# Deeper software pipeline for the expert feed-forward phase: larger rings, whole-bank first layer, second layer two tiles behind, reordered vector-engine loop

A Trainium2 kernel in raw Bass, reviewed for correctness before it was run.

## The reference

~~~python
import numpy as np
import jax
import jax.numpy as jnp
def _softmax(x, axis=-1):
    return jax.nn.softmax(x, axis=axis)
def _gelu(x):
    return jax.nn.gelu(x, approximate=True)
def _silu(x):
    return jax.nn.silu(x)
def _sigmoid(x):
    return jax.nn.sigmoid(x)
def _layernorm(x, axis=-1, eps=1e-05):
    m = jnp.mean(x, axis=axis, keepdims=True)
    v = jnp.var(x, axis=axis, keepdims=True)
    return (x - m) / jnp.sqrt(v + eps)
def _scatter_add(tgt, idx, src, axis=0):
    return tgt.at[idx].add(src)
def _segment_sum(src, seg, n):
    return jax.ops.segment_sum(src, seg, n)
kernel_name = 'mk_adj_ffn_d1_adj_r2_e6e06a'
def setup_inputs(seed: int=0):
    np.random.seed(seed)
    _w = jnp.asarray
    def _rec_inputs():
        import jax
        import jax.numpy as jnp
        _gk = jax.random.key(seed)
        x = -0.0002928 + 1 * jax.random.normal(jax.random.fold_in(_gk, 1), (128, 64, 128), jnp.float32)
        _a = jax.random.bernoulli(jax.random.fold_in(_gk, 2), 0.125, (128, 64, 64))
        _a = jnp.logical_or(_a, jnp.swapaxes(_a, -1, -2))
        _a = jnp.logical_or(_a, jnp.eye(64, dtype=bool))
        _af = _a.astype(jnp.float32)
        _af = _af * jax.random.uniform(jax.random.fold_in(_gk, 3), (128, 64, 64), jnp.float32, 0.05, 1)
        adj = _af
        return (x, adj)
    x, adj = _rec_inputs()
    def _L0_gnn_setup():
        import jax, jax.numpy as jnp
        import numpy as np
        B, N, D, H = (8, 1024, 128, 512)
        RMS_EPS = 1e-06
        def _rmsnorm(h, w, eps=RMS_EPS):
            var = jnp.mean(jnp.square(h), axis=-1, keepdims=True)
            return h * jax.lax.rsqrt(var + eps) * w
        key = jax.random.key(seed)
        ks = jax.random.split(key, 5)
        x = jax.random.normal(ks[0], (B, N, D), dtype=jnp.float32)
        adjacency = jax.random.uniform(ks[1], (B, N, N), dtype=jnp.float32)
        epsilon = jnp.zeros((), dtype=jnp.float32)
        W1 = jax.random.normal(ks[2], (D, H), dtype=jnp.float32) * (1.0 / np.sqrt(D))
        b1 = jnp.zeros((H,), dtype=jnp.float32)
        rms_weight = jnp.ones((H,), dtype=jnp.float32)
        W2 = jax.random.normal(ks[3], (H, D), dtype=jnp.float32) * (1.0 / np.sqrt(H))
        b2 = jnp.zeros((D,), dtype=jnp.float32)
        return {'x': x, 'adjacency': adjacency, 'epsilon': epsilon, 'W1': W1, 'b1': b1, 'rms_weight': rms_weight, 'W2': W2, 'b2': b2}
    _L0_gnn_all = _L0_gnn_setup()
    _L0_gnn_in = {k: v for k, v in _L0_gnn_all.items() if k in ('epsilon', 'W1', 'b1', 'rms_weight', 'W2', 'b2')}
    del _L0_gnn_all
    def _L0_ffn_setup():
        import jax, jax.numpy as jnp
        import numpy as np
        TOP_K = 2
        key = jax.random.key(seed)
        ks = jax.random.split(key, 4)
        B, L, D, H, E = (8, 2048, 128, 512, 8)
        s = 0.02
        return {'x': jax.random.normal(ks[0], (B, L, D), jnp.float32), 'Wg': jax.random.normal(ks[1], (D, E), jnp.float32) * s, 'bg': jnp.zeros((E,), jnp.float32), 'W1': jax.random.normal(ks[2], (E, D, H), jnp.float32) * s, 'b1': jnp.zeros((E, H), jnp.float32), 'W2': jax.random.normal(ks[3], (E, H, D), jnp.float32) * s, 'b2': jnp.zeros((E, D), jnp.float32)}
    _L0_ffn_all = _L0_ffn_setup()
    _L0_ffn_in = {k: v for k, v in _L0_ffn_all.items() if k in ('Wg', 'bg', 'W1', 'b1', 'W2', 'b2')}
    del _L0_ffn_all
    return {'x': x, 'adj': adj, 'L0_gnn_epsilon': _L0_gnn_in['epsilon'], 'L0_gnn_W1': _L0_gnn_in['W1'], 'L0_gnn_b1': _L0_gnn_in['b1'], 'L0_gnn_rms_weight': _L0_gnn_in['rms_weight'], 'L0_gnn_W2': _L0_gnn_in['W2'], 'L0_gnn_b2': _L0_gnn_in['b2'], 'L0_ffn_Wg': _L0_ffn_in['Wg'], 'L0_ffn_bg': _L0_ffn_in['bg'], 'L0_ffn_W1': _L0_ffn_in['W1'], 'L0_ffn_b1': _L0_ffn_in['b1'], 'L0_ffn_W2': _L0_ffn_in['W2'], 'L0_ffn_b2': _L0_ffn_in['b2']}
def reference(x, adj, L0_gnn_epsilon, L0_gnn_W1, L0_gnn_b1, L0_gnn_rms_weight, L0_gnn_W2, L0_gnn_b2, L0_ffn_Wg, L0_ffn_bg, L0_ffn_W1, L0_ffn_b1, L0_ffn_W2, L0_ffn_b2):
    import jax
    import jax.numpy as jnp
    def _L0_gnn_ref(x, adjacency, epsilon, W1, b1, rms_weight, W2, b2):
        import jax, jax.numpy as jnp
        import numpy as np
        B, N, D, H = (8, 1024, 128, 512)
        RMS_EPS = 1e-06
        def _rmsnorm(h, w, eps=RMS_EPS):
            var = jnp.mean(jnp.square(h), axis=-1, keepdims=True)
            return h * jax.lax.rsqrt(var + eps) * w
        neighbor_sum = jnp.einsum('bnm,bmd->bnd', adjacency, x)
        agg = epsilon * x + neighbor_sum
        h = jnp.einsum('bnd,dh->bnh', agg, W1) + b1
        h = jax.nn.silu(_rmsnorm(h, rms_weight))
        out = jnp.einsum('bnh,hd->bnd', h, W2) + b2
        return out
    def _L0_ffn_ref(x, Wg, bg, W1, b1, W2, b2):
        import jax, jax.numpy as jnp
        import numpy as np
        TOP_K = 2
        B, L, D = x.shape
        E = W1.shape[0]
        xf = x.reshape(-1, D)
        gate_logits = xf @ Wg + bg
        top_w, top_i = jax.lax.top_k(gate_logits, TOP_K)
        top_w = jax.nn.softmax(top_w, axis=-1)
        w_dense = jnp.sum(jax.nn.one_hot(top_i, E, dtype=xf.dtype) * top_w[..., None], axis=1)
        out = jnp.zeros_like(xf)
        for e in range(E):
            h = jax.nn.gelu(xf @ W1[e] + b1[e], approximate=False)
            out = out + w_dense[:, e:e + 1] * (h @ W2[e] + b2[e])
        return out.reshape(B, L, D)
    x = x + _L0_gnn_ref(_layernorm(x, axis=-1), adj, L0_gnn_epsilon, L0_gnn_W1, L0_gnn_b1, L0_gnn_rms_weight, L0_gnn_W2, L0_gnn_b2)
    x = x + _L0_ffn_ref(_layernorm(x, axis=-1), L0_ffn_Wg, L0_ffn_bg, L0_ffn_W1, L0_ffn_b1, L0_ffn_W2, L0_ffn_b2)
    return x
_drawn_inputs = setup_inputs
def setup_inputs(seed=0):
    import zlib
    import numpy as np
    out = dict(_drawn_inputs(seed))
    spreads = {'L0_gnn_b1': (0.0, 0.295),
     'L0_gnn_rms_weight': (1.0, 0.2),
     'L0_gnn_b2': (0.0, 0.1),
     'L0_ffn_bg': (0.0, 0.1),
     'L0_ffn_b1': (0.0, 0.566),
     'L0_ffn_b2': (0.0, 0.1)}
    factors = {}
    for name, (base, spread) in spreads.items():
        noise = np.random.default_rng([zlib.crc32(name.encode()), seed]).standard_normal(out[name].shape)
        drawn = base * np.exp(spread * noise) if base else spread * noise
        out[name] = jnp.asarray(drawn.astype(out[name].dtype))
    for name, factor in factors.items():
        out[name] = (out[name] * factor).astype(out[name].dtype)
    return out
~~~

## The kernel before

This version passed the check below.

Parts that the change does not touch are left out, as marked.

~~~python
from contextlib import ExitStack
import numpy as np
import concourse.bass as bass
from concourse import mybir
F32 = mybir.dt.float32
BF16 = mybir.dt.bfloat16
I32 = mybir.dt.int32
U32 = mybir.dt.uint32
ALU = mybir.AluOpType
ACT = mybir.ActivationFunctionType
AX = mybir.AxisListType
P = 128
JT = 4
GROUP = JT * P
SLOTS = 128
TOP_K = 2
RING = 16
BLOCKS = 4
LN_EPS = 1e-5
RMS_EPS = 1e-6
EARLY_GROUPS = 12
SECOND_GROUPS = 4
STATS_FROM = 5
TOKEN, PLACE, WEIGHT, MEAN, RSTD, X2 = 0, 1, 2, 4, 5, 6
WID = X2 + P
FWD = WID + P
class Chain:
    def __init__(self, engine, sem):
        self.engine, self.sem, self.n = engine, sem, 0
    def link(self, instruction):
        self.n += 1
        instruction.then_inc(self.sem, 1)
        self.engine.wait_ge(self.sem, self.n)
def moe_gnn(nc, x, x_t, adj_t, epsilon, g_w1, g_b1, vectors, g_w2, g_b2, f_wg, f_bg, f_w1, f_w2, f_b2, out):
    T, D = out.shape
    H = g_w1.shape[1]
    E = f_wg.shape[1]
    NODES = 64
    C = H // P
    G = T // GROUP
    KE = TOP_K * E
    ZW = P + E
    PAY = X2 + ZW
    REGION = T + SLOTS
    DUMMY = E * REGION
    TILES = (T + E * (SLOTS - 1)) // SLOTS
    NT = TOP_K * TILES
    EARLY = (EARLY_GROUPS * GROUP - E * (SLOTS - 1)) // SLOTS
    SECONDS = (SECOND_GROUPS * GROUP - E * (SLOTS - 1)) // SLOTS
    BLOCK = 2 * C * P + C + P
    OB1, OB2, OW2 = C * P, C * P + C, C * P + C + P
    NV = vectors.shape[0]
    GRW, GB2, FB1 = 0, C, C + 1
    XT_RING, ADJ_RING = 4, 8
    AHEAD = 4
    assert EARLY >= RING + KE and D == P and C == 4 and G > 8 and SLOTS == P
    with ExitStack() as ctx:
        def sb(name, shape, dt=F32):
            return ctx.enter_context(nc.sbuf_tensor(name, shape, dt))
        def sem(name):
            return ctx.enter_context(nc.semaphore(name))
        rows = [nc.dram_tensor(f"dispatched_rows{k}", (DUMMY + SLOTS, WID), F32).ap() for k in range(TOP_K)]
        forwarded = nc.dram_tensor("forwarded_rows", (DUMMY + SLOTS, FWD), F32).ap()
        rrms_rows = nc.dram_tensor("rrms_rows", (2, GROUP), F32).ap()
        ident = sb("ident", [P, P])
        eps_ident = sb("eps_ident", [P, P])
        ones = sb("ones", [P, P])
        minus_ones = sb("minus_ones", [P, P])
        ones_bf = sb("ones_bf", [P, P], BF16)
        before = sb("before", [P, P], BF16)
        table_warm = sb("table_warm", [P, 1])
        neg_half = sb("neg_half", [P, 3 * JT])
        expert_no = sb("expert_no", [P, E])
        tile_no = sb("tile_no", [P, 1])
        region_base = sb("region_base", [P, KE])
        pad_rows = sb("pad_rows", [P, FWD])
        eps_col = sb("eps_col", [P, 1])
        bg_all = sb("bg_all", [P, E])
        w1b = sb("w1b", [P, H])
# ... lines 80 to 85 left out
        experts = sb("experts", [P, E * BLOCK])
        block_w = sb("block_w", [P, BLOCKS, OW2])
        spare = block_w[:].rearrange("p b w -> p (b w)")
        w1g = spare[:, 0:H]
        b1_row = spare[0:1, H:2 * H]
# ... lines 91 to 124 left out
        region_end = sb("region_end", [P, KE], I32)
        count_i = sb("count_i", [P, KE], I32)
        tiles_i = sb("tiles_i", [P, KE], I32)
        tiles_f = sb("tiles_f", [P, KE])
        zeros_e = sb("zeros_e", [P, E])
        tiles_cum = sb("tiles_cum", [P, KE])
        early_next = sb("early_next", [P, KE])
        taken_cum = sb("taken_cum", [P, KE])
        taken = sb("taken", [P, KE])
        taken_step = sb("taken_step", [P, KE])
        tile_first = sb("tile_first", [P, 1])
        first_row = sb("first_row", [P, TOP_K])
        skip = sb("skip", [P, KE])
        passed = sb("passed", [P, KE])
        skipped = sb("skipped", [P, KE])
        tile_expert = sb("tile_expert", [P, TOP_K])
        tile_row = sb("tile_row", [P, TOP_K])
        over = sb("over", [P, TOP_K])
        early_expert = sb("early_expert", [P, TOP_K], I32)
        early_row = sb("early_row", [P, TOP_K], I32)
        expert_tab = sb("expert_tab", [P, TOP_K], I32)
        row_tab = sb("row_tab", [P, TOP_K], I32)
        slot_rows = sb("slot_rows", [P, RING, FWD])
        slot_n = sb("slot_n", [P, AHEAD + 1, P])
        slot_t = sb("slot_t", [P, 2, SLOTS])
        gelu_t = sb("gelu_t", [P, 2, C, SLOTS])
        y_bias = sb("y_bias", [P, 2, P])
        rrms_all = slot_rows[:, 8:12, :].rearrange("p r w -> p (r w)")[:, 0:GROUP]
        ps = ctx.enter_context(nc.psum_tensor("ps", [P, 8, 512], F32))
        H_BANKS, X2_BANK, AGG_BANK, QR_BANK, SM_BANK = 3, 3, 5, 6, 7
        PR, TO = 64, 192
        SPREAD_FROM = 3
        LAST_GATE, LAST_RANKS, LAST_FIRSTS = 9, 9, 11
        SECONDS_FROM = 3
        TURN_BANK, Y_BANK, FH_BANKS = 5, X2_BANK, 3
        x_loaded = [sem(f"x_loaded{g}") for g in range(G)]
        adj_loaded = [sem(f"adj_loaded{g}") for g in range(G)]
        xt_loaded = [sem(f"xt_loaded{g}") for g in range(G)]
        w1_loaded = sem("w1_loaded")
        b1_loaded = sem("b1_loaded")
        eps_loaded = sem("eps_loaded")
        gate_loaded = sem("gate_loaded")
        w2_loaded = sem("w2_loaded")
        experts_loaded = sem("experts_loaded")
        pool_consts = sem("pool_consts")
        setup_pe = sem("setup_pe")
        setup_act = sem("setup_act")
        setup_dve = sem("setup_dve")
        eps_ready = sem("eps_ready")
        clear_chain = sem("clear_chain")
# ... lines 175 to 232 left out
        def live(g):
            return 0 <= g < G
        def after(engine, semaphore, value):
            if value >= 1:
                engine.wait_ge(semaphore, value)
# ... lines 238 to 243 left out
        def rrms_of(g, j):
            return powers[:, g - 1, 0, j:j + 1] if g else rrms0[:, j:j + 1]
        def expert_of(engine, i):
            if i < EARLY:
                place = early_expert[i:i + 1, 0:1]
# ... lines 249 to 267 left out
        def _(sp):
            def load_x(g):
                sp.dma_start(xs[:, cols(g), :], x[:, cols(g), :]).then_inc(x_loaded[g], 16)
            def load_adj(g):
                sp.dma_start(adj_in[:, g % ADJ_RING, :, :], adj_t[:, cols(g), :]).then_inc(adj_loaded[g], 16)
            def load_xt(g):
                sp.dma_start(xs_t[:, g % XT_RING, :],
# ... lines 275 to 310 left out
            sp.wait_ge(pool_consts, 5)
            sp.dma_start(rows[0][DUMMY:DUMMY + SLOTS, :], pad_rows[:, 0:WID]).then_inc(padded, 16)
            sp.dma_start(forwarded[DUMMY:DUMMY + SLOTS, :], pad_rows[:]).then_inc(padded, 16)
            def pad(g):
                end = sp.value_load(region_end[0:1, g:g + 1], min_val=0, max_val=DUMMY - SLOTS)
                if g < E:
                    sp.dma_start(rows[0][bass.ds(end, SLOTS), :], pad_rows[:, 0:WID]).then_inc(padded, 16)
                else:
                    sp.dma_start(forwarded[bass.ds(end, SLOTS), :], pad_rows[:]).then_inc(padded, 16)
            def load_slots(i):
                r = i % RING
                if i >= RING:
                    sp.wait_ge(added[r], 16 * (i // RING))
                first = row_of(sp, i)
                if i < TILES + SECONDS:
                    sp.dma_start(slot_rows[:, r, 0:WID],
                                 rows[i // TILES][bass.ds(first, SLOTS), :]).then_inc(slots_loaded[r], 16)
                else:
                    sp.dma_start(slot_rows[:, r, :],
                                 forwarded[bass.ds(first, SLOTS), :]).then_inc(slots_loaded[r], 16)
                return first
            def load_prior(i, first):
                sp.dma_start(slot_rows[:, i % RING, WID:FWD],
                             forwarded[bass.ds(first, SLOTS), WID:FWD]).then_inc(prior_loaded[i - TILES], 16)
            sp.wait_ge(early_table_ready, 1)
            sp.wait_ge(early_dispatched, 16 * JT * EARLY_GROUPS)
# ... lines 337 to 363 left out
            for i in range(TILES + SECONDS - RING, TILES):
                sp.wait_ge(added[i % RING], 16 * (i // RING + 1))
            for i in range(TILES, TILES + SECONDS, 2):
                load_slots(SECONDS + TILES + (i - TILES) // 2)
# ... lines 368 to 371 left out
            for r in range(RING):
                sp.wait_ge(added[r], 16 * len(range(r, NT, RING)))
        @block.gpsimd
        def _(pool):
# ... lines 376 to 409 left out
            def dispatch(g, j, k):
# ... lines 411 to 416 left out
                pool.indirect_dma_start(
                    rows[k], bass.IndirectOffsetOnAxis(row_idx[:, g, j * TOP_K + k:j * TOP_K + k + 1], 0),
                    payload[:, g * JT + j, 0:WID], None).then_inc(signal, 16)
            def second(n):
                dispatch(n // JT, n % JT, 1)
# ... lines 422 to 466 left out
        def _(pe):
            def bank(b, first, width):
                return ps[:, b, first:first + width]
            def busy(count):
                for _ in range(count):
                    pe.matmul(bank(SM_BANK, 0, P), ones[:], ones[:], start=True, stop=True)
            def setup_w1_t():
                pe.wait_ge(setup_dve, 1)
                for c in range(C):
                    mm = pe.transpose(bank(1, c * P, P), w1b[:, c * P:(c + 1) * P], ident[:])
                mm.then_inc(setup_pe, 1)
            def setup_quad():
                pe.wait_ge(setup_act, 1)
                for c in range(C):
                    mm = pe.matmul(bank(2, 0, P), w1b_t[:, c, :], w1b_t[:, c, :],
                                   start=(c == 0), stop=(c == C - 1))
                mm.then_inc(setup_pe, 1)
            def setup_turns():
                pe.wait_ge(gate_loaded, 32)
                pe.matmul(bank(4, 0, E), ones[:], wg[:], start=True, stop=True).then_inc(setup_pe, 1)
                pe.transpose(bank(3, 0, NV), vec_rows[:], ident[0:NV, 0:NV]).then_inc(setup_pe, 1)
            def setup_w2_t():
                pe.wait_ge(w2_loaded, 32)
                pe.wait_ge(setup_dve, 4)
                for c in range(C):
                    mm = pe.transpose(bank(3, c * P, P), w2e[:, c, 0:P], ident[:])
                mm.then_inc(setup_pe, 1)
            def setup_gate():
                pe.wait_ge(setup_act, 3)
                pe.wait_ge(setup_dve, 4)
                for c in range(C):
                    mm = pe.matmul(bank(4, c * E, E), w2_t[:, c, :], ident_wg[:, P:ZW], start=True, stop=True)
                mm.then_inc(setup_pe, 1)
            def aggregate(g):
                pe.wait_ge(xn_ready, g + 1)
                pe.wait_ge(adj_ready, g + 1)
                after(pe, agg_copied, g)
                for j in range(JT):
                    mm = pe.matmul(bank(AGG_BANK, j * P, P), xn[:, g % 3, j, :], adj_blocks[:, g % 4, j, :],
                                   start=True, stop=True)
                mm.then_inc(agg_done, 1)
            def quadratic(g):
                pe.wait_ge(agg_copied, g + 1)
# ... lines 510 to 515 left out
            def sum_squares(g):
                pe.wait_ge(prod_ready, g + 1)
                for j in range(JT):
                    mm = pe.transpose(bank(q_bank(g), j * P, P), prod[:, j * P:(j + 1) * P], ident[:])
                mm.then_inc(ms_done, 1)
            def spread(g):
                if g == 0:
# ... lines 523 to 525 left out
                for j in range(JT):
                    mm = pe.transpose(bank(QR_BANK, j * P, P), rrms_of(g, j).to_broadcast([P, P]), ident[:])
                mm.then_inc(spread_done, 1)
            def first_layer(s, chunks):
                pe.wait_ge(agg_r_ready, s + 1)
# ... lines 531 to 549 left out
            def prefix(g):
# ... lines 551 to 553 left out
                W = JT * KE
# ... lines 555 to 558 left out
                for j in range(JT):
                    mm = pe.matmul(bank(SM_BANK, TO, KE), ones_bf[:], ch[:, j * KE:(j + 1) * KE],
                                   start=(j == 0), stop=(j == JT - 1))
                mm.then_inc(prefix_done, 1)
            pe.wait_ge(pool_consts, 2)
            busy(1)
# ... lines 565 to 567 left out
            pe.wait_ge(w1_loaded, 16)
            pe.matmul(bank(0, 0, H), minus_ones[:], w1g, start=False, stop=True).then_inc(setup_pe, 1)
            busy(2)
            setup_w1_t()
# ... lines 572 to 583 left out
            for s in range(G):
# ... lines 585 to 591 left out
                pe.wait_ge(xt_biased, s + 1)
                after(pe, x2_ready, 2 * s)
                residual(s, 0)
                residual(s, 1)
                second_layer(s, 0)
                if s + 1 < SPREAD_FROM:
                    spread(s + 1)
                second_layer(s, 1)
                if s == 0:
                    aggregate(2)
                residual(s, 2)
                second_layer(s, 2)
                if live(s + 2):
                    quadratic(s + 2)
                residual(s, 3)
                second_layer(s, 3).then_inc(l2_done, 1)
                if live(s - 1):
                    prefix(s - 1)
                if live(s + 3):
                    aggregate(s + 3)
                if live(s + 2):
                    sum_squares(s + 2)
            def turn(i):
                pe.wait_ge(slots_normed, i + 1)
                after(pe, slots_copied, i - 1)
                pe.transpose(bank(TURN_BANK + i % 2, 0, P), slot_n[:, i % (AHEAD + 1), :], ident[:]).then_inc(slots_turned, 1)
            def layer1(i):
                pe.wait_ge(slots_copied, i + 1)
                pe.wait_ge(block_ready, i + 1)
                for c in range(C):
                    after(pe, gelu_ready, 2 * (2 * i + c // 2 - FH_BANKS + 1))
                    mm = pe.matmul(bank((2 * i + c // 2) % FH_BANKS, c % 2 * SLOTS, SLOTS),
                                   block_w[:, i % BLOCKS, c * P:(c + 1) * P], slot_t[:, i % 2, :],
                                   start=True, stop=True)
                    if c % 2:
                        mm.then_inc(fh_done, 1)
            def layer2(i):
                if i == EARLY:
                    pe.wait_ge(tables_ready, 1)
                at = expert_of(pe, i)
                pe.wait_ge(gelu_ready, C * i + C)
                after(pe, y_chain, i - 1)
                if i == 0:
                    pe.wait_ge(x2_ready, 2 * G)
                for c in range(C):
                    mm = pe.matmul(bank(Y_BANK + i % 2, 0, P), gelu_t[:, i % 2, c, :],
                                   experts[:, bass.ds(at + (OW2 + c * P), P)],
                                   start=(c == 0), stop=(c == C - 1))
                mm.then_inc(y_done, 1)
            pe.wait_ge(early_table_ready, 1)
            turn(0)
            turn(1)
            layer1(0)
            for i in range(1, NT):
                if i == LAST_RANKS:
                    prefix(G - 1)
                if i + 1 < NT:
                    turn(i + 1)
                layer1(i)
                layer2(i - 1)
            layer2(NT - 1)
        @block.scalar
        def _(act):
            act.dma_start(b1_row, g_b1).then_inc(b1_loaded, 16)
            act.dma_start(w1g, g_w1).then_inc(w1_loaded, 16)
            act.dma_start(eps_col[:], epsilon.to_broadcast([P, 1])).then_inc(eps_loaded, 16)
            act.wait_ge(pool_consts, 2)
            act.activation(table_warm[:], ones[:, 0:1], ACT.Silu)
            act.wait_ge(eps_loaded, 16)
            act.activation(eps_ident[:], ident[:], ACT.Identity, scale=eps_col[:, 0:1]).then_inc(eps_ready, 1)
            act.wait_ge(w1_loaded, 16)
            act.dma_start(wg[:], f_wg).then_inc(gate_loaded, 16)
            act.dma_start(vec_rows[:], vectors).then_inc(gate_loaded, 16)
            def turn_w1():
                act.wait_ge(setup_pe, 2)
                act.copy(spare[:, 3 * H:4 * H], ps[:, 1, :]).then_inc(setup_act, 1)
            def take_quad():
                act.wait_ge(setup_pe, 3)
                act.activation(quad[:], ps[:, 2, 0:P], ACT.Copy, scale=1.0 / H).then_inc(setup_act, 1)
            def turn_w2():
                act.wait_ge(setup_pe, 6)
                act.copy(spare[:, 4 * H:5 * H], ps[:, 3, :]).then_inc(setup_act, 1)
            def silu(s, c):
                act.wait_ge(h_done, C * s + c + 1)
                if c == 0:
                    after(act, l2_done, s)
                act.activation(hidden[:, c, :], ps[:, (C * s + c) % H_BANKS, :], ACT.Silu,
                               scale=vec_cols[:, GRW + c:GRW + c + 1]).then_inc(hidden_ready, 1)
            def bias_xt(g):
# ... lines 681 to 683 left out
            def take_x2(g):
                act.wait_ge(l2_done, g + 1)
                for h in range(2):
                    act.copy(payload[:, g * JT + h:(g + 1) * JT:2, X2:PAY],
                             ps[:, X2_BANK + h, 0:2 * ZW].rearrange("p (j w) -> p j w", j=2)).then_inc(x2_ready, 1)
            def tanh(g):
                act.wait_ge(gap_ready, g + 1)
                act.wait_ge(powers_ready, g + 1)
                act.copy(payload[:, cols(g), RSTD], powers[:, g + 1, 1, :]).then_inc(rstd_stored, 1)
                act.activation(half_tanh[:, cols(g)], gap[:, cols(g)], ACT.Tanh, scale=0.5).then_inc(tanh_ready, 1)
            def copy_agg(g):
# ... lines 695 to 698 left out
            def norm1(g):
                act.wait_ge(shift_ready, g + 1)
                after(act, xn_ready, g)
                after(act, agg_done, g - 2)
                for j in range(JT):
                    m = act.activation(xn[:, g % 3, j, :], xs[:, g * JT + j, :], ACT.Identity,
# ... lines 705 to 710 left out
            norm1(1)
            turn_w2()
            copy_agg(1)
            act.wait_ge(setup_dve, 4)
            bias_xt(0)
            for s in range(G):
                for c in range(C):
                    silu(s, c)
                if s == 0:
                    norm1(2)
                    copy_agg(2)
                if live(s + 3):
                    norm1(s + 3)
                if live(s + 1):
                    bias_xt(s + 1)
                if s == G - 1:
                    act.activation(table_warm[:], ones[:, 0:1], ACT.Gelu)
                if live(s - 1):
                    tanh(s - 1)
                take_x2(s)
                if live(s + 3):
                    copy_agg(s + 3)
            def copy_slots(i):
                act.wait_ge(slots_turned, i + 1)
                after(act, fh_done, 2 * (i - 1))
                act.copy(slot_t[:, i % 2, :], ps[:, TURN_BANK + i % 2, 0:SLOTS]).then_inc(slots_copied, 1)
            def gelu(i):
                after(act, y_done, i - 1)
                for c in range(C):
                    act.wait_ge(fh_done, 2 * i + c // 2 + 1)
                    act.activation(gelu_t[:, i % 2, c, :],
                                   ps[:, (2 * i + c // 2) % FH_BANKS, c % 2 * SLOTS:(c % 2 + 1) * SLOTS], ACT.Gelu,
                                   bias=block_w[:, i % BLOCKS, OB1 + c:OB1 + c + 1]).then_inc(gelu_ready, 1)
            copy_slots(0)
            for i in range(NT):
                if i == LAST_GATE:
                    tanh(G - 1)
                if i + 1 < NT:
                    copy_slots(i + 1)
                gelu(i)
        @block.vector
        def _(dve):
            ln1 = Chain(dve, ln1_chain)
            ln2 = Chain(dve, ln2_chain)
            gate = Chain(dve, gate_chain)
            ranks = Chain(dve, row_chain)
            setup = Chain(dve, setup_dve)
            squares = Chain(dve, ms_chain)
            def stats1_of(g):
                dve.wait_ge(x_loaded[g], 16)
                for j in range(JT):
                    m = dve.bn_stats(stats1[:, j, :], xs[:, g * JT + j, :])
                ln1.link(m)
                for j in range(JT):
                    m = dve.bn_aggr(mv1[:, g * JT + j, :], stats1[:, j, :])
                ln1.link(m)
                var = var1[:, cols(g)] if g < STATS_FROM else powers_in[:, g - STATS_FROM + 1, 2, :]
                dve.tensor_scalar(var, mv1[:, cols(g), 1], LN_EPS, None, ALU.add).then_inc(var1_ready, 1)
            def norm1(g):
                if g < STATS_FROM:
                    dve.wait_ge(rstd1_ready, g + 1)
                else:
                    dve.wait_ge(powers_ready, g - STATS_FROM + 1)
                after(dve, xn_ready, g - 1)
                dve.scalar_tensor_tensor(xn_shift[:, g % 2, :], mv1[:, cols(g), 0], -1.0, rstd1_of(g),
                                         ALU.mult, ALU.mult).then_inc(shift_ready, 1)
            def place_adj(g):
                dve.wait_ge(adj_loaded[g], 16)
                after(dve, agg_done, g - 3)
                for h in range(P // NODES):
                    half = slice(h * NODES, (h + 1) * NODES)
# ... lines 782 to 786 left out
            def product(g):
                dve.wait_ge(q_done, g + 1)
                after(dve, ms_done, g)
                dve.tensor_tensor(prod[:], agg[:, g % 3, :], ps[:, q_bank(g), :], ALU.mult).then_inc(prod_ready, 1)
            def mean_square(g):
                dve.wait_ge(ms_done, g + 1)
                squares.link(dve.tensor_reduce(sum_sq[:], ps[:, q_bank(g), :].rearrange("p (j d) -> p j d", j=JT),
                                               AX.X, ALU.add))
                dve.tensor_scalar(mean_sq_of(g), sum_sq[:], RMS_EPS, RMS_EPS,
                                  ALU.add, ALU.max).then_inc(ms_ready, 1)
            def scale_agg(g):
                after(dve, h_done, C * (g - 1))
# ... lines 799 to 802 left out
                else:
                    dve.wait_ge(rrms_spread, 16 * (g - SPREAD_FROM + 1))
                    dve.tensor_tensor(agg_r[:, g % 2, :].rearrange("p (j q) -> p j q", j=JT),
                                      agg[:, g % 3, :].rearrange("p (j q) -> p j q", j=JT),
                                      rrms_all.rearrange("p (q j) -> p j q", j=JT),
                                      ALU.mult).then_inc(agg_r_ready, 1)
            def stats2_of(g):
                dve.wait_ge(x2_ready, 2 * (g + 1))
                for j in range(JT):
                    m = dve.bn_stats(stats2[:, j, :], payload[:, g * JT + j, X2:X2 + P])
                ln2.link(m)
            def moments2_of(g):
                mine = payload[:, cols(g), :]
                for j in range(JT):
                    m = dve.bn_aggr(payload[:, g * JT + j, MEAN:RSTD + 1], stats2[:, j, :])
                ln2.link(m)
                dve.tensor_scalar(powers_in[:, g + 1, 1, :], mine[:, :, RSTD], LN_EPS, None,
                                  ALU.add).then_inc(var2_ready, 1)
            def gate_scores(g):
                dve.wait_ge(powers_ready, g + 1)
                rstd2 = powers[:, g + 1, 1, :].rearrange("p (j a) -> p j a", a=1)
                gate.link(dve.tensor_tensor(scaled[:], payload[:, cols(g), X2 + P:PAY],
                                            rstd2.to_broadcast([P, JT, E]), ALU.mult))
                gate.link(dve.tensor_tensor(logits[:], scaled[:],
                                            bg_all[:].rearrange("p (a e) -> p a e", a=1).to_broadcast([P, JT, E]),
                                            ALU.add))
            def gate_top(g):
                for j in range(JT):
                    m = dve.max(top_vals[:, j, :], logits[:, j, :])
                gate.link(m)
            def gate_index(g):
                for j in range(JT):
                    m = dve.max_index(top_idx[:, j, :], top_vals[:, j, :], logits[:, j, :])
                gate.link(m)
            def gate_choice(g):
# ... lines 838 to 847 left out
                m.then_inc(chosen_ready, 1)
            def rank_rows(g):
                dve.wait_ge(prefix_done, g + 1)
                ranks.link(dve.tensor_tensor(
                    row_cand[:], ps[:, SM_BANK, PR:PR + JT * KE].rearrange("p (j g) -> p j g", j=JT),
                    next_row[:].rearrange("p (a g) -> p a g", a=1).to_broadcast([P, JT, KE]), ALU.add))
                dve.tensor_tensor(next_row[:], next_row[:], ps[:, SM_BANK, TO:TO + KE],
                                  ALU.add).then_inc(prefix_used, 1)
                ranks.link(dve.tensor_tensor(
                    row_cand[:], row_cand[:], chosen[:, g % 2, :].rearrange("p (j g) -> p j g", j=JT), ALU.mult))
            def place_rows(g):
                ranks.link(dve.tensor_reduce(
                    row_f[:], row_cand[:].rearrange("p j (k e) -> p (j k) e", k=TOP_K), AX.X, ALU.add))
# ... lines 861 to 932 left out
            def ends():
                tables.link(dve.tensor_copy(region_end[:], next_row[:]))
                dve.tensor_tensor(tiles_f[:], next_row[:], region_base[:], ALU.subtract).then_inc(ends_ready, 1)
            def last_tables_1():
                dve.wait_ge(ends_ready, 1)
                tables.link(dve.tensor_scalar(count_i[:], tiles_f[:], float(SLOTS - 1), None, ALU.add))
# ... lines 939 to 941 left out
                tables.link(dve.tensor_tensor(tiles_f[:], tiles_f[:], taken[:], ALU.subtract))
            def last_tables_2():
                dve.tensor_scalar(skip[:], tiles_f[:], -float(SLOTS), float(REGION), ALU.mult, ALU.add)
                for k in range(TOP_K):
                    ks = slice(k * E, (k + 1) * E)
                    m = dve.tensor_tensor_scan(tiles_cum[:, ks], tiles_f[:, ks], zeros_e[:], 0.0, ALU.add, ALU.add)
                tables.link(m)
            def last_tables_3():
                dve.scalar_tensor_tensor(skip[:], taken_step[:], float(SLOTS), skip[:], ALU.mult, ALU.add)
                tables.link(dve.tensor_scalar(passed[:], tiles_cum[:], tile_no[:, 0:1], None, ALU.is_le))
                dve.tensor_reduce(tile_expert[:], passed[:].rearrange("p (k e) -> p k e", k=TOP_K), AX.X, ALU.add)
            def last_tables_4():
                tables.link(dve.tensor_tensor(skipped[:], passed[:], skip[:], ALU.mult))
                tables.link(dve.tensor_reduce(tile_row[:], skipped[:].rearrange("p (k e) -> p k e", k=TOP_K),
                                              AX.X, ALU.add))
                dve.tensor_scalar(over[:], tile_expert[:], float(E), float(DUMMY), ALU.is_ge, ALU.mult)
            def last_tables_5():
# ... lines 959 to 962 left out
                dve.tensor_scalar(row_tab[:], tile_row[:], float(DUMMY), None, ALU.min).then_inc(tables_ready, 1)
            def copy_block(i, at):
                after(dve, y_done, i - BLOCKS + 1)
                dve.tensor_copy(block_w[:, i % BLOCKS, :], experts[:, bass.ds(at, OW2)]).then_inc(block_ready, 1)
            def norm_slots(i):
                dve.wait_ge(slots_loaded[i % RING], 16 * (i // RING + 1))
                after(dve, slots_turned, i - AHEAD)
                row = slot_rows[:, i % RING, :]
# ... lines 971 to 1001 left out
            for s in range(1, G):
# ... lines 1003 to 1016 left out
                if s == G - 1:
                    norm_slots(0)
                    norm_slots(1)
                if live(s - 1):
                    gate_scores(s - 1)
                    gate_top(s - 1)
                if s + 1 < SPREAD_FROM:
                    scale_agg(s + 1)
                if live(s - 1):
                    gate_index(s - 1)
                    gate_choice(s - 1)
                if s == EARLY_GROUPS + 1:
                    early_table_2()
                if live(s + 2):
                    product(s + 2)
                if live(s + 1) and s + 1 >= SPREAD_FROM:
                    scale_agg(s + 1)
                if s == G - 2:
                    first_at = expert_of(dve, 0)
                    second_at = expert_of(dve, 1)
                    third_at = expert_of(dve, 2)
                    copy_block(0, first_at)
                if s == G - 1:
                    copy_block(1, second_at)
                    norm_slots(2)
                    norm_slots(3)
                    copy_block(2, third_at)
                if live(s - 1):
                    rank_rows(s - 1)
                    place_rows(s - 1)
                if s == SECOND_GROUPS:
                    dve.wait_ge(prefix_used, SECOND_GROUPS)
                    early_counts(1)
            def finish(i):
                r = i % RING
                dve.wait_ge(y_done, i + 1)
                dve.tensor_tensor(y_bias[:, i % 2, :], ps[:, Y_BANK + i % 2, 0:P],
                                  block_w[:, i % BLOCKS, OB2:OB2 + P], ALU.add).then_inc(y_chain, 1)
                dve.wait_ge(y_chain, i + 1)
                row = slot_rows[:, r, :]
                dve.scalar_tensor_tensor(row[:, WID:FWD], y_bias[:, i % 2, :], row[:, WEIGHT:WEIGHT + 1],
                                         row[:, X2:WID], ALU.mult, ALU.add).then_inc(y_ready, 1)
            def take_second(i):
                dve.wait_ge(y_done, i + 1)
                dve.tensor_tensor(slot_rows[:, i % RING, X2:WID], ps[:, Y_BANK + i % 2, 0:P],
                                  block_w[:, i % BLOCKS, OB2:OB2 + P], ALU.add).then_inc(y_chain, 1)
            def close_second(i):
                row = slot_rows[:, i % RING, :]
                dve.wait_ge(y_chain, i + 1)
                if i < TILES + SECONDS:
                    dve.wait_ge(prior_loaded[i - TILES], 16)
                dve.scalar_tensor_tensor(row[:, WID:FWD], row[:, X2:WID], row[:, WEIGHT + 1:WEIGHT + 2],
                                         row[:, WID:FWD], ALU.mult, ALU.add).then_inc(y_ready, 1)
            at = expert_of(dve, 3)
            for i in range(NT):
                if i + AHEAD < NT:
                    norm_slots(i + AHEAD)
                if TILES < i <= TILES + SECONDS:
                    dve.wait_ge(y_chain, i)
                if i + 3 < NT:
                    copy_block(i + 3, at)
                if i + 4 == EARLY:
                    dve.wait_ge(tables_ready, 1)
                if i + 4 < NT:
                    at = expert_of(dve, i + 4)
                if i < TILES:
                    finish(i)
                else:
                    take_second(i)
                if i == TILES + 4:
                    close_second(TILES)
                if TILES + 5 <= i <= TILES + SECONDS:
                    close_second(2 * i - TILES - 9)
                    close_second(2 * i - TILES - 8)
                if i > TILES + SECONDS:
                    close_second(i)
                if i == 0:
                    stats2_of(G - 1)
                if i == 1:
                    moments2_of(G - 1)
                if i == 3:
                    gate_scores(G - 1)
                if i == 4:
                    gate_top(G - 1)
                if i == 5:
                    gate_index(G - 1)
                if i == 6:
                    gate_choice(G - 1)
                if i == LAST_RANKS - 1:
                    rank_rows(G - 1)
                if i == LAST_RANKS:
                    place_rows(G - 1)
                if i == LAST_RANKS + 1:
                    ends()
                if i == LAST_RANKS + 3:
                    last_tables_1()
                if i == LAST_RANKS + 4:
                    last_tables_2()
                if i == LAST_RANKS + 5:
                    last_tables_3()
                if i == LAST_RANKS + 6:
                    last_tables_4()
                if i == LAST_RANKS + 7:
                    last_tables_5()
_IN = ["x", "x_t", "adj_t", "epsilon", "g_w1", "g_b1", "vectors", "g_w2", "g_b2", "f_wg", "f_bg", "f_w1", "f_w2",
       "f_b2"]
def kernel(x, adj, L0_gnn_epsilon, L0_gnn_W1, L0_gnn_b1, L0_gnn_rms_weight, L0_gnn_W2, L0_gnn_b2,
           L0_ffn_Wg, L0_ffn_bg, L0_ffn_W1, L0_ffn_b1, L0_ffn_W2, L0_ffn_b2):
    import concourse.bacc as bacc
    from concourse.bass_utils import run_bass_kernel_spmd
    B, N, D = x.shape
    E = L0_ffn_Wg.shape[1]
    given = {
        "x": np.asarray(x).reshape(-1, P, D).transpose(1, 0, 2),
        "x_t": np.asarray(x).reshape(B * N, D).T,
        "adj_t": np.asarray(adj).transpose(0, 2, 1).reshape(-1, P, N).transpose(1, 0, 2),
        "epsilon": np.asarray(L0_gnn_epsilon).reshape(1, 1),
        "g_w1": L0_gnn_W1,
        "g_b1": np.asarray(L0_gnn_b1).reshape(1, -1),
        "vectors": np.concatenate([np.asarray(a).reshape(-1, D) for a in
                                   (L0_gnn_rms_weight, L0_gnn_b2, L0_ffn_b1)]),
        "g_b2": np.asarray(L0_gnn_b2).reshape(1, -1),
        "g_w2": L0_gnn_W2,
        "f_wg": L0_ffn_Wg,
        "f_bg": np.asarray(L0_ffn_bg).reshape(1, E),
        "f_w1": L0_ffn_W1,
        "f_w2": L0_ffn_W2,
# ... lines 1144 to 1147 left out
    for name in _IN:
        a = np.ascontiguousarray(given[name])
        arrays[f"in_{name}"] = a
        args.append(nc.dram_tensor(f"in_{name}", a.shape, mybir.dt.from_np(a.dtype), kind="ExternalInput").ap())
    out = nc.dram_tensor("out_y", (B * N, D), F32, kind="ExternalOutput").ap()
# ... lines 1153 to 1156 left out
~~~

## The change

The expert phase is pipelined more deeply so that the tensor, scalar and vector engines wait on each other less. Layer 1 of a tile fills one whole PSUM bank and signals once, layer 2 runs `LAG` = 2 tiles behind, and the rings for weights, turned slots and GELU outputs grow to 6, 3 and 4 entries. The GELU ring takes over the finished adjacency buffer to save SBUF. On the vector engine each trip begins with the bias add that frees the output bank, then prepares tiles further ahead, and the last group's gating starts earlier.

~~~diff
--- before.py
+++ after.py
@@ -14,9 +14,9 @@
 GROUP = JT * P
 SLOTS = 128
 TOP_K = 2
 RING = 16
-BLOCKS = 4
+BLOCKS = 6
 LN_EPS = 1e-5
 RMS_EPS = 1e-6
 EARLY_GROUPS = 12
 SECOND_GROUPS = 4
@@ -51,9 +51,9 @@
     OB1, OB2, OW2 = C * P, C * P + C, C * P + C + P
     NV = vectors.shape[0]
     GRW, GB2, FB1 = 0, C, C + 1
     XT_RING, ADJ_RING = 4, 8
-    AHEAD = 4
+    AHEAD, LAG, TURNS, GELUS = 6, 2, 3, 4
     assert EARLY >= RING + KE and D == P and C == 4 and G > 8 and SLOTS == P
     with ExitStack() as ctx:
         def sb(name, shape, dt=F32):
             return ctx.enter_context(nc.sbuf_tensor(name, shape, dt))
@@ -145,10 +145,10 @@
         expert_tab = sb("expert_tab", [P, TOP_K], I32)
         row_tab = sb("row_tab", [P, TOP_K], I32)
         slot_rows = sb("slot_rows", [P, RING, FWD])
         slot_n = sb("slot_n", [P, AHEAD + 1, P])
-        slot_t = sb("slot_t", [P, 2, SLOTS])
-        gelu_t = sb("gelu_t", [P, 2, C, SLOTS])
+        slot_t = sb("slot_t", [P, TURNS, SLOTS])
+        gelu_t = adj_in[:].rearrange("p r j n -> p (r j n)").rearrange("p (t c s) -> p t c s", t=GELUS, c=C)
         y_bias = sb("y_bias", [P, 2, P])
         rrms_all = slot_rows[:, 8:12, :].rearrange("p r w -> p (r w)")[:, 0:GROUP]
         ps = ctx.enter_context(nc.psum_tensor("ps", [P, 8, 512], F32))
         H_BANKS, X2_BANK, AGG_BANK, QR_BANK, SM_BANK = 3, 3, 5, 6, 7
@@ -617,15 +617,14 @@
                 pe.transpose(bank(TURN_BANK + i % 2, 0, P), slot_n[:, i % (AHEAD + 1), :], ident[:]).then_inc(slots_turned, 1)
             def layer1(i):
                 pe.wait_ge(slots_copied, i + 1)
                 pe.wait_ge(block_ready, i + 1)
+                after(pe, gelu_ready, C * (i - FH_BANKS + 1))
                 for c in range(C):
-                    after(pe, gelu_ready, 2 * (2 * i + c // 2 - FH_BANKS + 1))
-                    mm = pe.matmul(bank((2 * i + c // 2) % FH_BANKS, c % 2 * SLOTS, SLOTS),
-                                   block_w[:, i % BLOCKS, c * P:(c + 1) * P], slot_t[:, i % 2, :],
+                    mm = pe.matmul(bank(i % FH_BANKS, c * SLOTS, SLOTS),
+                                   block_w[:, i % BLOCKS, c * P:(c + 1) * P], slot_t[:, i % TURNS, :],
                                    start=True, stop=True)
-                    if c % 2:
-                        mm.then_inc(fh_done, 1)
+                mm.then_inc(fh_done, 1)
             def layer2(i):
                 if i == EARLY:
                     pe.wait_ge(tables_ready, 1)
                 at = expert_of(pe, i)
@@ -633,24 +632,24 @@
                 after(pe, y_chain, i - 1)
                 if i == 0:
                     pe.wait_ge(x2_ready, 2 * G)
                 for c in range(C):
-                    mm = pe.matmul(bank(Y_BANK + i % 2, 0, P), gelu_t[:, i % 2, c, :],
+                    mm = pe.matmul(bank(Y_BANK + i % 2, 0, P), gelu_t[:, i % GELUS, c, :],
                                    experts[:, bass.ds(at + (OW2 + c * P), P)],
                                    start=(c == 0), stop=(c == C - 1))
                 mm.then_inc(y_done, 1)
             pe.wait_ge(early_table_ready, 1)
             turn(0)
             turn(1)
-            layer1(0)
-            for i in range(1, NT):
+            for i in range(NT + LAG):
                 if i == LAST_RANKS:
                     prefix(G - 1)
-                if i + 1 < NT:
-                    turn(i + 1)
-                layer1(i)
-                layer2(i - 1)
-            layer2(NT - 1)
+                if i < NT:
+                    layer1(i)
+                if i + 2 < NT:
+                    turn(i + 2)
+                if i >= LAG:
+                    layer2(i - LAG)
         @block.scalar
         def _(act):
             act.dma_start(b1_row, g_b1).then_inc(b1_loaded, 16)
             act.dma_start(w1g, g_w1).then_inc(w1_loaded, 16)
@@ -731,23 +730,24 @@
                 if live(s + 3):
                     copy_agg(s + 3)
             def copy_slots(i):
                 act.wait_ge(slots_turned, i + 1)
-                after(act, fh_done, 2 * (i - 1))
-                act.copy(slot_t[:, i % 2, :], ps[:, TURN_BANK + i % 2, 0:SLOTS]).then_inc(slots_copied, 1)
+                after(act, fh_done, i - TURNS + 1)
+                act.copy(slot_t[:, i % TURNS, :], ps[:, TURN_BANK + i % 2, 0:SLOTS]).then_inc(slots_copied, 1)
             def gelu(i):
-                after(act, y_done, i - 1)
+                after(act, y_done, i - GELUS + 1)
+                act.wait_ge(fh_done, i + 1)
                 for c in range(C):
-                    act.wait_ge(fh_done, 2 * i + c // 2 + 1)
-                    act.activation(gelu_t[:, i % 2, c, :],
-                                   ps[:, (2 * i + c // 2) % FH_BANKS, c % 2 * SLOTS:(c % 2 + 1) * SLOTS], ACT.Gelu,
+                    act.activation(gelu_t[:, i % GELUS, c, :],
+                                   ps[:, i % FH_BANKS, c * SLOTS:(c + 1) * SLOTS], ACT.Gelu,
                                    bias=block_w[:, i % BLOCKS, OB1 + c:OB1 + c + 1]).then_inc(gelu_ready, 1)
             copy_slots(0)
+            copy_slots(1)
             for i in range(NT):
                 if i == LAST_GATE:
                     tanh(G - 1)
-                if i + 1 < NT:
-                    copy_slots(i + 1)
+                if i + 2 < NT:
+                    copy_slots(i + 2)
                 gelu(i)
         @block.vector
         def _(dve):
             ln1 = Chain(dve, ln1_chain)
@@ -1046,78 +1046,76 @@
                     place_rows(s - 1)
                 if s == SECOND_GROUPS:
                     dve.wait_ge(prefix_used, SECOND_GROUPS)
                     early_counts(1)
-            def finish(i):
-                r = i % RING
+            def add_bias(i, into):
                 dve.wait_ge(y_done, i + 1)
-                dve.tensor_tensor(y_bias[:, i % 2, :], ps[:, Y_BANK + i % 2, 0:P],
+                dve.tensor_tensor(into, ps[:, Y_BANK + i % 2, 0:P],
                                   block_w[:, i % BLOCKS, OB2:OB2 + P], ALU.add).then_inc(y_chain, 1)
+            def close_first(i):
                 dve.wait_ge(y_chain, i + 1)
-                row = slot_rows[:, r, :]
+                row = slot_rows[:, i % RING, :]
                 dve.scalar_tensor_tensor(row[:, WID:FWD], y_bias[:, i % 2, :], row[:, WEIGHT:WEIGHT + 1],
                                          row[:, X2:WID], ALU.mult, ALU.add).then_inc(y_ready, 1)
-            def take_second(i):
-                dve.wait_ge(y_done, i + 1)
-                dve.tensor_tensor(slot_rows[:, i % RING, X2:WID], ps[:, Y_BANK + i % 2, 0:P],
-                                  block_w[:, i % BLOCKS, OB2:OB2 + P], ALU.add).then_inc(y_chain, 1)
             def close_second(i):
                 row = slot_rows[:, i % RING, :]
                 dve.wait_ge(y_chain, i + 1)
                 if i < TILES + SECONDS:
                     dve.wait_ge(prior_loaded[i - TILES], 16)
                 dve.scalar_tensor_tensor(row[:, WID:FWD], row[:, X2:WID], row[:, WEIGHT + 1:WEIGHT + 2],
                                          row[:, WID:FWD], ALU.mult, ALU.add).then_inc(y_ready, 1)
-            at = expert_of(dve, 3)
+            for i in range(4, AHEAD):
+                norm_slots(i)
+                copy_block(i - 1, expert_of(dve, i - 1))
+                if i == 4:
+                    stats2_of(G - 1)
+                    moments2_of(G - 1)
+            at = expert_of(dve, AHEAD - 1)
             for i in range(NT):
+                if i < TILES:
+                    add_bias(i, y_bias[:, i % 2, :])
+                else:
+                    add_bias(i, slot_rows[:, i % RING, X2:WID])
                 if i + AHEAD < NT:
                     norm_slots(i + AHEAD)
-                if TILES < i <= TILES + SECONDS:
-                    dve.wait_ge(y_chain, i)
-                if i + 3 < NT:
-                    copy_block(i + 3, at)
-                if i + 4 == EARLY:
+                if i + AHEAD - 1 < NT:
+                    copy_block(i + AHEAD - 1, at)
+                if i + AHEAD == EARLY:
                     dve.wait_ge(tables_ready, 1)
-                if i + 4 < NT:
-                    at = expert_of(dve, i + 4)
+                if i + AHEAD < NT:
+                    at = expert_of(dve, i + AHEAD)
                 if i < TILES:
-                    finish(i)
-                else:
-                    take_second(i)
+                    close_first(i)
                 if i == TILES + 4:
                     close_second(TILES)
                 if TILES + 5 <= i <= TILES + SECONDS:
                     close_second(2 * i - TILES - 9)
                     close_second(2 * i - TILES - 8)
                 if i > TILES + SECONDS:
                     close_second(i)
-                if i == 0:
-                    stats2_of(G - 1)
                 if i == 1:
-                    moments2_of(G - 1)
+                    gate_scores(G - 1)
+                if i == 2:
+                    gate_top(G - 1)
                 if i == 3:
-                    gate_scores(G - 1)
+                    gate_index(G - 1)
                 if i == 4:
-                    gate_top(G - 1)
-                if i == 5:
-                    gate_index(G - 1)
-                if i == 6:
                     gate_choice(G - 1)
+                if i == LAST_RANKS - 2:
+                    rank_rows(G - 1)
                 if i == LAST_RANKS - 1:
-                    rank_rows(G - 1)
+                    place_rows(G - 1)
                 if i == LAST_RANKS:
-                    place_rows(G - 1)
-                if i == LAST_RANKS + 1:
                     ends()
+                if i == LAST_RANKS + 2:
+                    last_tables_1()
                 if i == LAST_RANKS + 3:
-                    last_tables_1()
+                    last_tables_2()
                 if i == LAST_RANKS + 4:
-                    last_tables_2()
+                    last_tables_3()
                 if i == LAST_RANKS + 5:
-                    last_tables_3()
+                    last_tables_4()
                 if i == LAST_RANKS + 6:
-                    last_tables_4()
-                if i == LAST_RANKS + 7:
                     last_tables_5()
 _IN = ["x", "x_t", "adj_t", "epsilon", "g_w1", "g_b1", "vectors", "g_w2", "g_b2", "f_wg", "f_bg", "f_w1", "f_w2",
        "f_b2"]
 def kernel(x, adj, L0_gnn_epsilon, L0_gnn_W1, L0_gnn_b1, L0_gnn_rms_weight, L0_gnn_W2, L0_gnn_b2,
~~~

## The check

The check is the build for the chip, then a run in the instruction-level simulator with its race detector on. The run must end, and the outputs must be finite and agree with the reference within bounds. The ways it can end:

A. it passes
B. a data race: two accesses to the same memory (SBUF, PSUM or DRAM) that nothing orders, a PSUM bank conflict among them
C. a semaphore race: a wait that different increments can meet, or an increment or clear that is not ordered with a wait and can change what the wait sees
D. deadlock or hang: instructions wait on each other for ever, whether the build finds the cycle, the simulator stops, or the run times out
E. NaN or inf turns up in an output or on the way
F. wrong values: finite, but they differ from the reference by more than the check allows
G. a read of memory that was never written or still holds another tile's data, or an access out of bounds
H. the build refuses the kernel: no space, an operand or instruction that the hardware rules do not allow, or a check of the builder such as low-precision accumulation
I. the chip stops the program with an error

## The review, before the run

Constants: G=16, TILES=71, SECONDS=8, NT=142, EARLY=40, FH_BANKS=3, BLOCKS=6, AHEAD=6.

**Layer-1 banks.** `bank(i % FH_BANKS, c * SLOTS, SLOTS)` fills 512 fp32, exactly one bank. Its last reader is `gelu(i-3)`, and `after(pe, gelu_ready, C * (i - FH_BANKS + 1))` waits for 4(i-2). All four matmuls are complete groups, so clearing bits in a shared bank loses nothing. At the handover, PE's layer-2 work should already have waited for every silu. Safe.

**fh_done.** One increment per tile. `gelu` waits for i+1. `copy_slots` waits for i-2, which is `layer1(i-3)`, the last reader of `slot_t[i % 3]`. Safe in the visible code.

**gelu_t over adj_in.** 8·4·64 = 2048 = 4·4·128 floats. `aggregate(15)` waits `adj_ready` 16, and PE then raises `fh_done`, so the loads and `place_adj` reads precede the first GELU write. Reuse waits for y_done ≥ i-3, which is `layer2(i-4)`. Safe.

**Turn and output banks.** `turn(i)` waits for slots_copied ≥ i-1. `layer2(i)` waits for y_chain ≥ i-1, so `add_bias(i-2)` has read the bank. Safe.

**slot_n.** There are seven entries, and `norm_slots(i)` waits for slots_turned ≥ i-6. Safe.

**Progress.** `add_bias(i)` needs PE trip i+2, hence slots_normed ≥ i+5 and block_ready ≥ i+3. DVE has already supplied i+6 and i+5. `prefix(15)` on PE trip 9 needs `gate_choice`, now on DVE trip 4. `rank_rows` on trip 7 needs that prefix, which comes before `layer2(9)`. No cycle is visible. The hidden Pool order around the last `powers` is a small risk, because `gate_scores(15)` moved from trip 3 to trip 1.

**SBUF.** block_w +5152, slot_n +1024, slot_t +512, gelu_t -4096: net +2592 bytes per partition. A rough sum is near the usable limit, but the alias suggests that space was budgeted.

**y_bias.** `close_first(i)` waits for y_chain ≥ i+1 before `add_bias(i+1)` reuses the entry read by `close_first(i-1)`. Safe.

**block_w, the least trusted place.** On trip i, `copy_block(i + AHEAD - 1, at)` writes entry (i+5)%6 = (i-1)%6. Its last DVE reader is `add_bias(i-1)`, which reads `block_w[:, i % BLOCKS, OB2:OB2 + P]`. The guard `y_done` ≥ i covers PE and ACT reads, but not this DVE read. That needs y_chain ≥ i.

For i ≤ 71, `close_first(i-1)` has waited for exactly that. From trip 80 on, the preceding `close_second` has. Between them the old code had `if TILES < i <= TILES + SECONDS: dve.wait_ge(y_chain, i)`, and the change deletes it.

Take trip 72. `copy_block(77)` writes entry 5, which `add_bias(71)` read, so y_chain ≥ 72 is needed. Trip 71 has no close. The new leading `add_bias(72)` waits for y_done ≥ 73, but `layer2(72)` itself waited only for y_chain ≥ 71. The latest norm and copy that PE waited for before that matmul are `norm_slots(76)` on trip 70 and `copy_block(74)` on trip 69. Neither follows `add_bias(71)`.

The later trips fall short too. Trip 77 needs 77; the closes give 74 and the PE path gives 76. Trip 79 needs 79; both give 78. Trips 72 to 79 therefore have only program order on one engine. The visible code does not rely on that: `y_bias` has two entries, chained steps wait, and the deleted line covered exactly these trips. The Trainium skill's VectorE page says its drain is not a data-visibility fence, though its measurements are of read-after-write. If the detector treats write-after-read on one engine as unordered, it reports `add_bias(71)` against `copy_block(77)`. If it accepts in-order reads, the version probably passes.

**Numerics.** The arithmetic is unchanged.

A 25%, B 60%, C 1%, D 5%, E 1%, F 2%, G 1%, H 4%, I 1%.
Forecast: B

## The result

The version failed with a data race.

~~~text
RaceCondition: Single-core race (core 0)
WRITE(block_w) without proper synchronization with prior op READ(block_w) which is DVE instruction #1102, but this WRITE is only synchronized with DVE instructions through #1099.
Prior Instruction I-16366 : DVE TensorTensor wait:S[y_done]>=72 out=[dt.float32@slot_rows_set+1840:[[4192, 128], [1, 128]]] in=[dt.float32@ps_set+2048:[[4096, 128], [1, 128]], dt.float32@block_w_set+3736:[[3864, 128], [1, 128]]] op=AluOpType.add  update:S[y_chain]++1
Current Instruction I-16391 : DVE TensorCopy out=[dt.float32@block_w_set+3220:[[3864, 128], [1, 644]]] in=[dt.float32@experts_set:R[DVE_tmp_16394][[9248, 128], [1, 644]]]  update:S[block_ready]++1
~~~

## The repair

A later version passed the same check. Against the failing version:

~~~diff
--- before.py
+++ after.py
@@ -1071,18 +1071,20 @@
                     moments2_of(G - 1)
             at = expert_of(dve, AHEAD - 1)
             for i in range(NT):
                 if i < TILES:
                     add_bias(i, y_bias[:, i % 2, :])
                 else:
                     add_bias(i, slot_rows[:, i % RING, X2:WID])
                 if i + AHEAD < NT:
                     norm_slots(i + AHEAD)
+                if TILES < i <= TILES + SECONDS:
+                    dve.wait_ge(y_chain, i)
                 if i + AHEAD - 1 < NT:
                     copy_block(i + AHEAD - 1, at)
                 if i + AHEAD == EARLY:
                     dve.wait_ge(tables_ready, 1)
                 if i + AHEAD < NT:
                     at = expert_of(dve, i + AHEAD)
                 if i < TILES:
                     close_first(i)
                 if i == TILES + 4:
~~~

## Why

**The fault.** The change deletes one guard from the vector-engine loop:

`if TILES < i <= TILES + SECONDS:` / `dve.wait_ge(y_chain, i)`

It stood directly before the `copy_block` call. On trip `i` the new loop calls `copy_block(i + AHEAD - 1, at)`, which writes `block_w` entry (i+5) % 6 = (i-1) % 6. The last VectorE reader of that entry is `add_bias(i-1)`, through `block_w[:, i % BLOCKS, OB2:OB2 + P]`. That read raises `y_chain` to `i` when it finishes. The guard inside `copy_block`, `after(dve, y_done, i - BLOCKS + 1)`, shows that layer 2 of tile i-1 is done. It says nothing of the bias add that follows it.

**Tying the message to trips.** One entry of `block_w` is OW2 = 512 + 4 + 128 = 644 floats, and six make the 3864 in the message.

- The read waits for `S[y_done]>=72`, so it is `add_bias(71)`. It reads offset 3736 = 5·644 + 516, the bias of entry 5. Its output offset 1840 = 7·262 + 6 is slot 71 % 16 = 7, columns from `X2`.
- The write starts at 3220 = 5·644 and covers 644 floats, the whole of entry 5. The first copy into entry 5 after trip 71 is `copy_block(77)`, on trip 72.

**Why trip 72 comes first.**

- From trip 1 to trip 71 the previous trip ran `close_first(i-1)`, whose `dve.wait_ge(y_chain, i + 1)` comes to the needed value `i`.
- Trip 71 is the first with a second-choice tile. It runs no close, so on trip 72 no `y_chain` wait for 72 has been passed.
- The new leading `add_bias(72)` waits for `y_done` ≥ 73. PE's `layer2(72)` waited only for `y_chain` ≥ 71.
- Before that layer 2, PE had also waited through `turn(76)` for `norm_slots(76)` and through `layer1(74)` for `copy_block(74)`. VectorE issued both before `add_bias(71)`.

The detector therefore finds the write ordered after #1099 but not after #1102. After `norm_slots(76)`, the code issues `copy_block(75)`, `close_first(70)` and `add_bias(71)`. That fits #1099 being the last instruction of `norm_slots(76)`. It is not settled, because part of `norm_slots` is left out and it is not shown whether register loads are numbered.

By the same count trips 73 to 79 lack the order too (not run; the printed result holds one report). On trip 77 the closes reach 74 and the PE path 76, against a need of 77. From trip 80 the preceding `close_second` has waited for enough.

**The repair.** It puts the same two lines back before `copy_block`, for trips 72 to 79. On trip `i` the wait for `y_chain` ≥ i holds until `add_bias(i-1)` has completed, which is exactly the missing order. This is a cure: a real dependency is now waited on, not hidden. The printed repair contains nothing else.

The version before held the same line over a four-entry ring, where `copy_block(i + 3, at)` also wrote entry (i-1) % 4, and it passed. Growing the ring did not remove the need, because the lookahead grew with it.

**What has nothing to do with it.** The whole-bank first layer, the single `fh_done` increment, `LAG`, the three turned slots, the GELU ring over `adj_in` and the earlier gating of the last group all stay in the repaired version, which passes.

## On a chip

No harm on a chip is shown: both accesses are on the VectorE queue, and by the code other VectorE instructions, among them `copy_block(76)` and `add_bias(72)`, lie between the read and the write. The Trainium skill's page "VectorE: DVE Perf Modes" measures stale data for a read after a write on one engine and says one intervening VectorE op removes it; it reports no measurement of a write overtaking the read of an earlier instruction. So this may be only the checker's objection, but nothing shown proves the order safe in general.

## The review in hindsight

The review was right. The deciding step was to ask of `block_w` which VectorE instruction reads an entry last, and not to stop at the `y_done` guard: "The guard `y_done` ≥ i covers PE and ACT reads, but not this DVE read." It then found the trips on which no close supplies the wait, saw that the deleted line covered exactly those trips, and named `add_bias(71)` against `copy_block(77)`, the pair in the tool's message.

It also followed the indirect path through PE with numbers and showed that it stops short of `add_bias(71)`.

What it left open was whether the detector would take program order on one engine as enough, and it gave 25% to a pass for that reason. The deleted line, which makes VectorE wait for its own earlier bias add, was strong evidence in the code against that.

## What to carry to other kernels

When a change deletes a wait while reordering a loop, write down which read or write the wait ordered, and find for every trip the line that now does so. In a ring, list the readers on every engine, the writing engine included; a guard on another engine's counter need not cover the writer's own earlier read. Enlarging a ring and its lookahead by the same amount leaves the reuse distance as tight as before. Check the trips where one phase hands over to the next, since a wait that came as a side effect of the old phase may be absent there.
